# A change to a kernel

A Trainium2 kernel in Tile for eight cores. Each change is traced through the code before it is run; then its result is given, and at the end why.

## The reference

~~~python
import numpy as np
import jax
import jax.numpy as jnp
def _softmax(x, axis=-1):
    return jax.nn.softmax(x, axis=axis)
def _gelu(x):
    return jax.nn.gelu(x, approximate=True)
def _silu(x):
    return jax.nn.silu(x)
def _sigmoid(x):
    return jax.nn.sigmoid(x)
def _layernorm(x, axis=-1, eps=1e-5):
    m = jnp.mean(x, axis=axis, keepdims=True)
    v = jnp.var(x, axis=axis, keepdims=True)
    return (x - m) / jnp.sqrt(v + eps)
def _scatter_add(tgt, idx, src, axis=0):
    return tgt.at[idx].add(src)
def _segment_sum(src, seg, n):
    return jax.ops.segment_sum(src, seg, n)
kernel_name = 'mk_conv_seq_d1_conv_nchw256_8f67ee'
def setup_float32(seed: int = 0):
    np.random.seed(seed)
    _w = jnp.asarray
    def _rec_inputs():
        import jax
        import jax.numpy as jnp
        _gk = jax.random.key(0)
        x = 7.22e-05 + 1 * jax.random.normal(jax.random.fold_in(_gk, 1), (32, 256, 32, 32), jnp.float32)
        return x
    x = _rec_inputs()
    def _L0_conv_setup():
        import jax, jax.numpy as jnp
        import numpy as np
        GROUPS = 8
        EPS = 1e-05
        def _group_norm(x, w, b):
            B, C, H, W = x.shape
            xr = x.reshape(B, GROUPS, C // GROUPS, H, W)
            mean = xr.mean(axis=(2, 3, 4), keepdims=True)
            var = xr.var(axis=(2, 3, 4), keepdims=True)
            h = (xr - mean) * jax.lax.rsqrt(var + EPS)
            h = h.reshape(B, C, H, W)
            return h * w[None, :, None, None] + b[None, :, None, None]
        key = jax.random.key(0)
        ks = jax.random.split(key, 4)
        B, C, H, W = (32, 256, 32, 32)
        x = jax.random.normal(ks[0], (B, C, H, W), dtype=jnp.float32)
        norm_w = jnp.ones((C,), dtype=jnp.float32)
        norm_b = jnp.zeros((C,), dtype=jnp.float32)
        qkv_w = jax.random.normal(ks[1], (3 * C, C), dtype=jnp.float32) * (1.0 / np.sqrt(C))
        qkv_b = jnp.zeros((3 * C,), dtype=jnp.float32)
        proj_w = jax.random.normal(ks[2], (C, C), dtype=jnp.float32) * (1.0 / np.sqrt(C))
        proj_b = jnp.zeros((C,), dtype=jnp.float32)
        return {'x': x, 'norm_w': norm_w, 'norm_b': norm_b, 'qkv_w': qkv_w, 'qkv_b': qkv_b, 'proj_w': proj_w, 'proj_b': proj_b}
    _L0_conv_all = _L0_conv_setup()
    _L0_conv_in = {k: v for k, v in _L0_conv_all.items() if k in ('norm_w', 'norm_b', 'qkv_w', 'qkv_b', 'proj_w', 'proj_b', )}
    del _L0_conv_all
    return {
        "x": x,
        "L0_conv_norm_w": _L0_conv_in["norm_w"],
        "L0_conv_norm_b": _L0_conv_in["norm_b"],
        "L0_conv_qkv_w": _L0_conv_in["qkv_w"],
        "L0_conv_qkv_b": _L0_conv_in["qkv_b"],
        "L0_conv_proj_w": _L0_conv_in["proj_w"],
        "L0_conv_proj_b": _L0_conv_in["proj_b"],
    }
def reference_float32(x, L0_conv_norm_w, L0_conv_norm_b, L0_conv_qkv_w, L0_conv_qkv_b, L0_conv_proj_w, L0_conv_proj_b):
    import jax
    import jax.numpy as jnp
    def _L0_conv_ref(x, norm_w, norm_b, qkv_w, qkv_b, proj_w, proj_b):
        import jax, jax.numpy as jnp
        import numpy as np
        GROUPS = 8
        EPS = 1e-05
        def _group_norm(x, w, b):
            B, C, H, W = x.shape
            xr = x.reshape(B, GROUPS, C // GROUPS, H, W)
            mean = xr.mean(axis=(2, 3, 4), keepdims=True)
            var = xr.var(axis=(2, 3, 4), keepdims=True)
            h = (xr - mean) * jax.lax.rsqrt(var + EPS)
            h = h.reshape(B, C, H, W)
            return h * w[None, :, None, None] + b[None, :, None, None]
        B, C, H, W = x.shape
        h = _group_norm(x, norm_w, norm_b)
        qkv = jnp.einsum('bchw,oc->bohw', h, qkv_w) + qkv_b[None, :, None, None]
        q, k, v = jnp.split(qkv, 3, axis=1)
        N = H * W
        q = q.reshape(B, C, N).transpose(0, 2, 1)
        k = k.reshape(B, C, N)
        v = v.reshape(B, C, N).transpose(0, 2, 1)
        scale = C ** (-0.5)
        attn = jax.nn.softmax(jnp.einsum('bqc,bck->bqk', q, k) * scale, axis=-1)
        h = jnp.einsum('bqk,bkc->bqc', attn, v)
        h = h.transpose(0, 2, 1).reshape(B, C, H, W)
        h = jnp.einsum('bchw,oc->bohw', h, proj_w) + proj_b[None, :, None, None]
        return x + h
    def _gn(v, G=32, eps=1e-5):
        B_, C_, H_, W_ = v.shape
        g = v.reshape(B_, G, C_ // G, H_, W_)
        m = jnp.mean(g, axis=(2, 3, 4), keepdims=True)
        s = jnp.var(g, axis=(2, 3, 4), keepdims=True)
        return ((g - m) / jnp.sqrt(s + eps)).reshape(v.shape)
    def _ln_c(v, eps=1e-6):
        m = jnp.mean(v, axis=1, keepdims=True)
        s = jnp.var(v, axis=1, keepdims=True)
        return (v - m) / jnp.sqrt(s + eps)
    def _ln_t(v, eps=1e-5):
        m = jnp.mean(v, axis=-1, keepdims=True)
        s = jnp.var(v, axis=-1, keepdims=True)
        return (v - m) / jnp.sqrt(s + eps)
    def _to_tokens(v):
        B_, C_, H_, W_ = v.shape
        return v.reshape(B_, C_, H_ * W_).transpose(0, 2, 1)
    def _from_tokens(t, like):
        B_, C_, H_, W_ = like.shape
        return t.transpose(0, 2, 1).reshape(B_, C_, H_, W_)
    x = _L0_conv_ref(x, L0_conv_norm_w, L0_conv_norm_b, L0_conv_qkv_w, L0_conv_qkv_b, L0_conv_proj_w, L0_conv_proj_b)
    return x
_drawn_inputs = setup_float32
def setup_float32(seed=0):
    import zlib
    import numpy as np
    out = dict(_drawn_inputs(seed))
    spreads = {'L0_conv_norm_w': (1.0, 0.2),
     'L0_conv_norm_b': (0.0, 0.1),
     'L0_conv_qkv_b': (0.0, 0.1),
     'L0_conv_proj_b': (0.0, 0.1)}
    factors = {}
    for name, (base, spread) in spreads.items():
        noise = np.random.default_rng([zlib.crc32(name.encode()), seed]).standard_normal(out[name].shape)
        drawn = base * np.exp(spread * noise) if base else spread * noise
        out[name] = jnp.asarray(drawn.astype(out[name].dtype))
    for name, factor in factors.items():
        out[name] = (out[name] * factor).astype(out[name].dtype)
    return out
def setup_inputs():
    return {k: jnp.asarray(v).astype(jnp.bfloat16) for k, v in setup_float32(0).items()}
def reference(**inputs):
    out = reference_float32(**{k: v.astype(jnp.float32) for k, v in inputs.items()})
    return jax.tree.map(lambda v: v.astype(jnp.bfloat16), out)
~~~

## The kernel

This version passes the check below.

~~~python
import itertools
from concourse import mybir
from concourse import bass
from concourse.libnrt import PhysicalAddress, get_dma_mask_from_physical, logical_to_physical_core_id
from concourse.masks import make_identity
BF = mybir.dt.bfloat16
F32 = mybir.dt.float32
ALU = mybir.AluOpType
ACTF = mybir.ActivationFunctionType
ENG = mybir.EngineType
NB = 4
BLOCKS = [(b, q, 512) for b in range(NB - 1) for q in (0, 512)]
BLOCKS += [(NB - 1, q, 256) for q in range(0, 1024, 256)]
NCH = len(BLOCKS)
WHOLE = 3
CHUNKS = [c for n in range(NCH) for c in ([(n, (0, 1))] if n < WHOLE else [(n, (0,)), (n, (1,))])]
LN_SAFE = 40.0
def input_shard_spec():
    return {}
def target_of(arm):
    rank = arm.logical % 8
    pa = PhysicalAddress.from_phys(
        logical_to_physical_core_id(arm.logical - rank, arm.node_id_4), node_id=arm.node_id_4
    )
    return rank, pa
def kernel(tc, ins, outs):
    nc = tc.nc
    x = ins["x"].rearrange("b c h w -> b c (h w)")
    out = outs[0].rearrange("b c h w -> b c (h w)")
    with (
        tc.sbuf_pool(name="big", bufs=1) as big,
        tc.sbuf_pool(name="work", bufs=2) as work,
        tc.psum_pool(name="ps", bufs=2) as ps,
        tc.manual_schedule(engines={ENG.PE, ENG.Activation, ENG.DVE, ENG.Pool, ENG.SP}),
    ):
        land = [big.tile([128, 7, 2, nq] if n < WHOLE else [128, 2, 7, nq], BF, name=f"land{n}") for n, (_, _, nq) in enumerate(BLOCKS)]
        xt = [big.tile([128, 2, 1024], BF, name=f"xt{b}") for b in range(NB)]
        wqkv = big.tile([128, 6, 256], BF, name="wqkv")
        wp = big.tile([128, 2, 256], BF, name="wp")
        vrow = big.tile([14, 128], BF, name="vrow")
        nc.scalar.preload_act_table_set("natural_log_exp_and_others")
        for arm in tc.SwitchCoreId([ENG.SP, ENG.Activation], n=128):
            src = x[arm.logical % 8 * NB].rearrange("(h p) n -> p h n", p=128)
            nc.sync.dma_start(out=xt[0][:, 0:1], in_=src[:, 0:1])
            for i in range(2):
                nc.scalar.dma_start(out=xt[0][:, 1:2, i * 512:(i + 1) * 512], in_=src[:, 1:2, i * 512:(i + 1) * 512])
        def load_vec(eng, r0, name):
            src = ins[name].rearrange("(t p) -> t p", p=128)
            eng.dma_start(out=vrow[r0:r0 + src.shape[0], :], in_=src)
        load_vec(nc.sync, 0, "L0_conv_norm_w")
        nc.sync.dma_start(out=wqkv[:], in_=ins["L0_conv_qkv_w"].rearrange("(t p) c -> p t c", p=128))
        nc.sync.dma_start(out=wp[:], in_=ins["L0_conv_proj_w"].rearrange("(t p) c -> p t c", p=128))
        warm = big.tile([128, 512], BF, name="warm")
        nc.vector.memset(warm[:], 0.0)
        ident = big.tile([128, 128], BF, name="ident")
        make_identity(nc, ident[:])
        load_vec(nc.gpsimd, 2, "L0_conv_norm_b")
        load_vec(nc.gpsimd, 4, "L0_conv_qkv_b")
        load_vec(nc.gpsimd, 10, "L0_conv_proj_b")
        G = big.tile([128, 128], F32, name="G")
        nc.vector.memset(G[:], 0.0)
        for g in range(4):
            nc.vector.memset(G[32 * g:32 * g + 32, 32 * g:32 * g + 32], 1.0 / 32)
        ones = big.tile([128, 128], BF, name="ones")
        nc.gpsimd.memset(ones[:], 1.0)
        spare = work.tile([128, 8, 512], BF, name="P", tag="P")
        junk = spare[:, 0:2, :].rearrange("p a n -> p (a n)")
        mine = big.tile([128, NCH], F32, name="mine")
        flags = big.tile([128, 7, NCH], F32, name="flags")
        nc.gpsimd.memset(flags[:], 0.0)
        def mm_tile(dt=F32, n=512):
            return ps.tile([128, n], dt, name="mm", tag="mm", bufs=4)
        def sp_tile(dt=F32, n=2 * 512):
            return ps.tile([128, n], dt, name="sp", tag="sp", bufs=2)
        wps = sp_tile(F32, 512)
        def warm_up(k):
            for _ in range(2 * k):
                nc.tensor.matmul(wps[:, 0:256], lhsT=warm[:, 0:128], rhs=warm[:, 0:256], start=True, stop=True)
        warm_up(9)
        M32 = big.tile([128, 2, 256], F32, name="M32")
        Mbf = big.tile([128, 2, 256], BF, name="Mbf")
        W32 = big.tile([128, 2, 256], F32, name="W32")
        Wbf = big.tile([128, 2, 256], BF, name="Wbf")
        wpT = big.tile([128, 2, 256], BF, name="wpT")
        vec = big.tile([128, 12], F32, name="vec")
        vecb = big.tile([128, 12], BF, name="vecb")
        cst = big.tile([128, 4], F32, name="cst")
        vt = [big.tile([128, 8, 256], BF, name=f"vt{i}") for i in range(2)]
        state = [dict() for _ in range(NB)]
        late = []
        def flush():
            todo = sorted(late, key=lambda t: t[0])
            late.clear()
            for _, f in todo:
                f()
        def stats_dve(b, h):
            s = state[b]
            if "mv" not in s:
                s["mv"] = work.tile([128, 2, 2], F32, name="mv", tag="mv")
            st = work.tile([128, 2, 6], F32, name="st", tag="st")
            ag = work.tile([128, 2], F32, name="ag", tag="ag")
            for i in range(2):
                nc.vector.bn_stats(st[:, i, :], xt[b][:, h, i * 512:(i + 1) * 512])
            nc.vector.bn_aggr(ag[:], st[:].rearrange("p a s -> p (a s)"))
            nc.vector.tensor_copy(s["mv"][:, 0, h:h + 1], ag[:, 0:1])
            nc.vector.scalar_tensor_tensor(s["mv"][:, 1, h:h + 1], ag[:, 0:1], ag[:, 0:1], ag[:, 1:2],
                                           op0=ALU.mult, op1=ALU.add)
        def stats_act(b, h):
            s = state[b]
            if "mv" not in s:
                s["mv"] = work.tile([128, 2, 2], F32, name="mv", tag="mv")
            nc.scalar.activation(junk, xt[b][:, h, :], ACTF.Identity, scale=1.0 / 1024,
                                 accum_out=s["mv"][:, 0, h:h + 1])
            nc.scalar.activation(junk, xt[b][:, h, :], ACTF.Square, scale=1.0 / 32,
                                 accum_out=s["mv"][:, 1, h:h + 1])
        def group(b):
            s = state[b]
            gps = mm_tile(F32, 4)
            nc.tensor.matmul(gps[:], lhsT=G[:], rhs=s["mv"][:].rearrange("p s h -> p (s h)"), start=True, stop=True)
            v2 = work.tile([128, 2], F32, name="v2", tag="v2")
            r = work.tile([128, 2], F32, name="r", tag="r")
            a = work.tile([128, 2], F32, name="a", tag="a")
            gm = work.tile([128, 2], F32, name="gm", tag="gm")
            mb = work.tile([128, 2], BF, name="mb", tag="mb")
            nc.vector.tensor_copy(gm[:], gps[:, 0:2])
            nc.vector.tensor_mul(v2[:], gm[:], gm[:])
            nc.vector.scalar_tensor_tensor(v2[:], gps[:, 2:4], 1e-5, v2[:], op0=ALU.add, op1=ALU.subtract)
            nc.scalar.activation(v2[:], v2[:], ACTF.Ln)
            nc.scalar.activation(r[:], v2[:], ACTF.Exp, scale=-0.5)
            nc.gpsimd.tensor_copy(mb[:], gm[:])
            nc.gpsimd.tensor_tensor(a[:], r[:], vec[:, 0:2], op=ALU.mult)
            s.update(r=r, a=a, mb=mb)
        def scale_one(b, key, src, urgent=False):
            s = state[b]
            s[key] = dst = work.tile([128, 2, 256], BF, name=key, tag=key)
            for h in range(2):
                if urgent:
                    nc.vector.tensor_scalar(dst[:, h, :], src[:, h, :], s["r"][:, h:h + 1], vec[:, h:h + 1],
                                            op0=ALU.mult, op1=ALU.mult)
                else:
                    eng = nc.vector if key == "Mb" else nc.gpsimd
                    eng.tensor_scalar_mul(dst[:, h, :], src[:, h, :], s["a"][:, h:h + 1])
        def offset(b, key, w, k):
            s = state[b]
            ups = mm_tile(F32, 2)
            for h in range(2):
                for c in range(2):
                    nc.tensor.matmul(ups[:, h:h + 1], lhsT=s[w][:, c, h * 128:(h + 1) * 128],
                                     rhs=s["mb"][:, c:c + 1], start=(c == 0), stop=(c == 1))
            s[key] = u = work.tile([128, 2], F32, name=key, tag=key, bufs=3)
            nc.vector.tensor_sub(u[:], cst[:, 2 * k:2 * k + 2], ups[:])
            if k == 0:
                nc.vector.tensor_mul(u[:], u[:], s["a"][:])
        def proj_t(b, q, h):
            s = state[b]
            if "t" not in s:
                s["t"] = work.tile([128, 2, 1024], BF, name="t", tag="t")
            p = mm_tile()
            for c in range(2):
                nc.tensor.matmul(p[:], lhsT=s["Mb"][:, c, h * 128:(h + 1) * 128],
                                 rhs=xt[b][:, c, q * 512:(q + 1) * 512], start=(c == 0), stop=(c == 1))
            return p
        def evac_t(b, q, h, p):
            s = state[b]
            dst = s["t"][:, h, q * 512:(q + 1) * 512]
            if h:
                nc.vector.tensor_scalar(dst, p[:], s["a"][:, h:h + 1], s["ut"][:, h:h + 1],
                                        op0=ALU.mult, op1=ALU.add)
            else:
                nc.scalar.activation(dst, p[:], ACTF.Identity, scale=s["a"][:, h:h + 1], bias=s["ut"][:, h:h + 1])
        def proj_v(b, j):
            s = state[b]
            p = mm_tile()
            for jj in range(2):
                for c in range(2):
                    nc.tensor.matmul(p[:, jj * 256:(jj + 1) * 256],
                                     lhsT=xt[b][:, c, (2 * j + jj) * 128:(2 * j + jj + 1) * 128],
                                     rhs=s["Wb"][:, c, :], start=(c == 0), stop=(c == 1))
            dst = vt[b % 2][:, 2 * j:2 * j + 2, :]
            copy = nc.vector.tensor_copy if j % 2 else nc.scalar.copy
            late.append((0, lambda: copy(dst, p[:].rearrange("p (j n) -> p j n", j=2))))
        blk = [dict() for _ in range(NCH)]
        def scores(n):
            b, q0, nq = BLOCKS[n]
            s = state[b]
            P = work.tile([128, 8, nq], BF, name="P", tag="P")
            A = work.tile([128, 2, nq], BF, name="A", tag="A")
            D = work.tile([128, nq], BF, name="D", tag="D")
            blk[n].update(P=P, D=D)
            def add(k):
                if k == 1:
                    nc.vector.tensor_add(A[:], P[:, 0:2, :], P[:, 2:4, :])
                else:
                    nc.vector.tensor_add(A[:], A[:], P[:, 2 * k:2 * k + 2, :])
                if k == 3:
                    nc.vector.tensor_add(D[:], A[:, 0, :], A[:, 1, :])
            g = 1024 // nq
            for k in range(8 // g):
                sp = sp_tile()
                for jj in range(g):
                    j = g * k + jj
                    for c in range(2):
                        nc.tensor.matmul(sp[:, jj * nq:(jj + 1) * nq], lhsT=xt[b][:, c, j * 128:(j + 1) * 128],
                                         rhs=s["t"][:, c, q0:q0 + nq], start=(c == 0), stop=(c == 1))
                flush()
                nc.scalar.activation(P[:, g * k:g * k + g, :], sp[:].rearrange("p (j n) -> p j n", j=g),
                                     ACTF.Exp, scale=1.0 / 16)
                for m in range(g * k // 2, g * (k + 1) // 2):
                    if m:
                        late.append((1, lambda m=m: add(m)))
                yield
        def attend(n, cc):
            b, q0, nq = BLOCKS[n]
            P, D = blk[n]["P"], blk[n]["D"]
            og = work.tile([128, 2, nq], BF, name="og", tag="og", bufs=3)
            rz = work.tile([128, 512], F32, name="rz", tag="rz")
            blk[n]["og"] = og
            def invert(zb):
                ln = work.tile([128, 512], F32, name="ln", tag="ln")
                nc.scalar.activation(ln[:, 0:nq], zb[:, 0:nq], ACTF.Ln)
                nc.scalar.activation(rz[:, 0:nq], ln[:, 0:nq], ACTF.Exp, scale=-1.0)
                late.append((3, lambda: nc.vector.tensor_reduce(
                    mine[:, n:n + 1], ln[:, 0:nq], axis=mybir.AxisListType.X, op=ALU.max, apply_absolute_value=True)))
            def finish(h, p):
                o = work.tile([128, 512], F32, name="o", tag="o")
                nc.vector.tensor_mul(o[:, 0:nq], p[:, 0:nq], rz[:, 0:nq])
                nc.vector.scalar_tensor_tensor(og[:, h, :], o[:, 0:nq], state[b]["uo"][:, h:h + 1],
                                               xt[b][:, h, q0:q0 + nq], op0=ALU.add, op1=ALU.add)
                hs = next(hs for m, hs in CHUNKS if m == n and h in hs)
                if h == hs[-1]:
                    ship(n, hs, cc)
            last = n == NCH - 1
            av = []
            for h in range(2):
                p = mm_tile()
                av.append(p)
                for jq in range(2):
                    for j in range(4 * jq, 4 * jq + 4):
                        nc.tensor.matmul(p[:, 0:nq], lhsT=vt[b % 2][:, j, h * 128:(h + 1) * 128], rhs=P[:, j, :],
                                         start=(j == 0), stop=(j == 7))
                    if (h, jq) == ((1, 0) if last else (0, 1)):
                        zb = mm_tile()
                        nc.tensor.matmul(zb[:, 0:nq], lhsT=ones[:], rhs=D[:], start=True, stop=True)
                        late.append((0, lambda zb=zb: invert(zb)))
                    if (h, jq) == ((1, 0) if last else (0, 1)):
                        late.append((2, lambda p=av[0]: finish(0, p)))
                    elif h == jq == 1:
                        late.append((2, lambda p=p: finish(1, p)))
                    yield
        def ship(n, hs, cc):
            b, q0, nq = BLOCKS[n]
            og, sem = blk[n]["og"], cc.sems[CHUNKS.index((n, hs))]
            h0, h1 = hs[0], hs[-1] + 1
            whole = len(hs) == 2
            nc.sync.dma_start(out=out[b, h0 * 128:h1 * 128, q0:q0 + nq].rearrange("(h p) n -> p h n", p=128),
                              in_=og[:, h0:h1, :])
            for arm in tc.SwitchCoreId([ENG.Pool, ENG.SP], n=128):
                rank, pa = target_of(arm)
                if rank:
                    cc.remote_dma(
                        land[n][:, rank - 1] if whole else land[n][:, h0, rank - 1],
                        og[:] if whole else og[:, h0, :], remote_sem=sem, pid=pa.pnc, routing_id=pa.rid,
                        dma_engine_mask=get_dma_mask_from_physical(arm.pa.phys, pa.phys),
                    )
                else:
                    if n == 0:
                        cc.wait_entry_barrier(synchronizes=[*(t[:] for t in land), flags[:]])
                    tot = 0
                    for r in range(1, 8):
                        src = logical_to_physical_core_id(arm.logical + r, arm.node_id_4)
                        tot += get_dma_mask_from_physical(src, arm.pa.phys).bit_count()
                    cc.wait_inc(sem, tot, acquire=[land[n][:] if whole else land[n][:, h0]])
                    dst = out.rearrange("(r b) (h p) n -> b h p r n", b=NB, p=128)
                    for h in hs:
                        nc.sync.dma_start(out=dst[b, h, :, 1:8, q0:q0 + nq], in_=land[n][:, :, h] if whole else land[n][:, h])
        def ship_flags(cc):
            for arm in tc.SwitchCoreId([ENG.Pool], n=128):
                rank, pa = target_of(arm)
                if rank:
                    cc.remote_dma(
                        flags[:, rank - 1], mine[:], remote_sem=cc.sems[len(CHUNKS)], pid=pa.pnc, routing_id=pa.rid,
                        dma_engine_mask=get_dma_mask_from_physical(arm.pa.phys, pa.phys),
                    )
                else:
                    tot = 0
                    for r in range(1, 8):
                        src = logical_to_physical_core_id(arm.logical + r, arm.node_id_4)
                        tot += get_dma_mask_from_physical(src, arm.pa.phys).bit_count()
                    cc.wait_inc(cc.sems[len(CHUNKS)], tot, acquire=[flags[:]])
        def run(*streams):
            todo = [[0, k, g] for k, g in streams]
            first = todo[0]
            while todo:
                st = min(todo, key=lambda t: (t[0] + (0.1 if t is first else 0.5)) / t[1])
                st[0] += 1
                if next(st[2], "end") == "end" or st[0] == st[1]:
                    for _ in st[2]:
                        pass
                    todo.remove(st)
        with tc.collective(replica_groups=[list(range(8))], shared_outs=[*(t[:] for t in land), flags[:]], sems=len(CHUNKS) + 1) as cc:
            stats_act(0, 0)
            stats_dve(0, 1)
            for b in range(1, NB):
                nc.vector.memset(xt[b][:, 0:2, 0:1], 0.0)
            for arm in tc.SwitchCoreId([ENG.SP], n=128):
                for b in range(1, NB):
                    nc.sync.dma_start(out=xt[b][:], in_=x[arm.logical % 8 * NB + b].rearrange("(h p) n -> p h n", p=128))
            mps = sp_tile(F32, 512)
            for h in range(2):
                for o in range(2):
                    nc.tensor.matmul(mps[:, h * 256:(h + 1) * 256], lhsT=wqkv[:, o, h * 128:(h + 1) * 128],
                                     rhs=wqkv[:, 2 + o, :], start=(o == 0), stop=(o == 1))
            nc.scalar.copy(Mbf[:], mps[:, 0:512].rearrange("p (h n) -> p h n", h=2))
            nc.scalar.copy(M32[:], mps[:, 0:512].rearrange("p (h n) -> p h n", h=2))
            vps = mm_tile(BF, 16)
            nc.tensor.transpose(vps[:, 0:12], vrow[0:12, :], ident[0:12, 0:12])
            nc.vector.tensor_copy(vec[:], vps[:, 0:12])
            nc.gpsimd.tensor_copy(vecb[:], vec[:])
            group(0)
            warm_up(1)
            tps = mm_tile(BF)
            for o in range(2):
                for t in range(2):
                    nc.tensor.transpose(tps[:, o * 256 + t * 128:o * 256 + (t + 1) * 128],
                                        wp[:, t, o * 128:(o + 1) * 128], ident[:])
            warm_up(2)
            cps = mm_tile(F32, 2)
            for h in range(2):
                hs = slice(h * 128, (h + 1) * 128)
                for o in range(2):
                    nc.tensor.matmul(cps[:, h:h + 1], lhsT=wqkv[:, 2 + o, hs], rhs=vecb[:, 4 + o:5 + o],
                                     start=(o == 0), stop=False)
                for c in range(2):
                    nc.tensor.matmul(cps[:, h:h + 1], lhsT=Mbf[:, c, hs], rhs=vecb[:, 2 + c:3 + c],
                                     start=False, stop=(c == 1))
            warm_up(2)
            nc.vector.tensor_copy(wpT[:], tps[:].rearrange("p (h n) -> p h n", h=2))
            scale_one(0, "Mb", M32, True)
            nc.vector.tensor_copy(cst[:, 0:2], cps[:])
            offset(0, "ut", "Mb", 0)
            p00 = proj_t(0, 0, 0)
            p01 = proj_t(0, 0, 1)
            evac_t(0, 0, 0, p00)
            evac_t(0, 0, 1, p01)
            gw = mm_tile()
            for h in range(2):
                for o in range(2):
                    nc.tensor.matmul(gw[:, h * 256:(h + 1) * 256], lhsT=wqkv[:, 4 + o, h * 128:(h + 1) * 128],
                                     rhs=wpT[:, o, :], start=(o == 0), stop=(o == 1))
            p10 = proj_t(0, 1, 0)
            p11 = proj_t(0, 1, 1)
            nc.vector.tensor_copy(W32[:], gw[:].rearrange("p (h n) -> p h n", h=2))
            evac_t(0, 1, 0, p10)
            scale_one(0, "Wb", W32, True)
            evac_t(0, 1, 1, p11)
            nc.gpsimd.tensor_copy(Wbf[:], W32[:])
            def const_v():
                cps = mm_tile(F32, 2)
                for h in range(2):
                    hs = slice(h * 128, (h + 1) * 128)
                    for o in range(2):
                        nc.tensor.matmul(cps[:, h:h + 1], lhsT=wpT[:, o, hs], rhs=vecb[:, 8 + o:9 + o],
                                         start=(o == 0), stop=False)
                    for c in range(2):
                        nc.tensor.matmul(cps[:, h:h + 1], lhsT=Wbf[:, c, hs], rhs=vecb[:, 2 + c:3 + c],
                                         start=False, stop=(c == 1))
                nc.vector.tensor_add(cst[:, 2:4], cps[:], vec[:, 10:12])
                offset(0, "uo", "Wb", 1)
                yield
            def stats(b):
                for h in range(2):
                    stats_dve(b, h)
                    yield
            def pause():
                yield
            def scales(b):
                group(b)
                yield
                scale_one(b, "Mb", M32)
                scale_one(b, "Wb", W32)
                yield
            def make_t(b):
                for q in range(2):
                    for h in range(2):
                        if q + h == 0:
                            p = proj_t(b, 0, 0)
                            offset(b, "ut", "Mb", 0)
                        else:
                            p = proj_t(b, q, h)
                        late.append((0, lambda q=q, h=h, p=p: evac_t(b, q, h, p)))
                        yield
            def make_v(b):
                for j in range(4):
                    proj_v(b, j)
                    if b and j == 1:
                        offset(b, "uo", "Wb", 1)
                    yield
            def s_len(n):
                return 8 * BLOCKS[n][2] // 1024
            for n in range(NCH):
                b, q0, nq = BLOCKS[n]
                if n == 2:
                    flush()
                streams = [(s_len(n), scores(n))]
                if n:
                    streams.append((4, attend(n - 1, cc)))
                if n == 0:
                    streams.append((5, itertools.chain(make_v(0), const_v())))
                    streams.append((3, itertools.chain(pause(), stats(1))))
                elif n == 1:
                    streams.append((7, itertools.chain(pause(), scales(1), make_t(1))))
                elif q0 == 0:
                    streams.append((4, make_v(b)))
                    if b + 1 < NB:
                        streams.append((4, itertools.chain(stats(b + 1), scales(b + 1))))
                elif q0 == 512 and b + 1 < NB:
                    streams.append((4, make_t(b + 1)))
                run(*streams)
            flush()
            for k in range(4):
                if k == 0:
                    tail = attend(NCH - 1, cc)
                next(tail)
                flush()
            ship_flags(cc)
            top = big.tile([128, 2], F32, name="top")
            safe = big.tile([128, 1], mybir.dt.int32, name="safe")
            nc.vector.tensor_reduce(top[:, 0:1], flags[:].rearrange("p r k -> p (r k)"), axis=mybir.AxisListType.X, op=ALU.max)
            nc.vector.tensor_reduce(top[:, 1:2], mine[:], axis=mybir.AxisListType.X, op=ALU.max)
            nc.vector.tensor_scalar(safe[:], top[:, 0:1], top[:, 1:2], LN_SAFE, op0=ALU.max, op1=ALU.is_le)
        def redo(b):
            xf = xt[0]
            nc.sync.dma_start(out=xf[:], in_=x[bass.ds(b, 1)].rearrange("o (h p) n -> p (o h) n", p=128))
            k = 0
            s = state[0] = dict()
            for h in range(2):
                stats_dve(k, h)
            group(k)
            scale_one(k, "Mb", M32)
            scale_one(k, "Wb", W32)
            offset(k, "ut", "Mb", 0)
            offset(k, "uo", "Wb", 1)
            for q in range(2):
                for h in range(2):
                    evac_t(k, q, h, proj_t(k, q, h))
            for j in range(4):
                proj_v(k, j)
                flush()
            with tc.For_i(0, 1024, 128) as q0:
                qs = bass.ds(q0, 128)
                sp = sp_tile()
                for g in range(2):
                    for c in range(2):
                        nc.tensor.matmul(sp[:, g * 512:(g + 1) * 512], lhsT=s["t"][:, c, qs],
                                         rhs=xf[:, c, g * 512:(g + 1) * 512], start=(c == 0), stop=(c == 1))
                m = work.tile([128, 1], F32, name="m", tag="m")
                z = work.tile([128, 1], F32, name="z", tag="z")
                nc.vector.tensor_reduce(m[:], sp[:], axis=mybir.AxisListType.X, op=ALU.max)
                nc.vector.tensor_scalar_mul(m[:], m[:], -1.0 / 16)
                both = work.tile([128, 8, 512], BF, name="P", tag="P")
                P = both[:, 0:2, :].rearrange("p a n -> p (a n)")
                PT = both[:, 2:4, :].rearrange("p a n -> p (a n)")
                nc.scalar.activation(P, sp[:], ACTF.Exp, scale=1.0 / 16, bias=m[:], accum_out=z[:])
                nc.vector.reciprocal(z[:], z[:])
                nc.vector.tensor_scalar_mul(P, P, z[:])
                pp = sp_tile(BF, 1024)
                for j in range(8):
                    nc.tensor.transpose(pp[:, j * 128:(j + 1) * 128], P[:, j * 128:(j + 1) * 128], ident[:])
                nc.scalar.copy(PT, pp[:])
                og = work.tile([128, 2, 128], BF, name="og", tag="og", bufs=3)
                for h in range(2):
                    av = mm_tile()
                    for j in range(8):
                        nc.tensor.matmul(av[:, 0:128], lhsT=vt[k % 2][:, j, h * 128:(h + 1) * 128],
                                         rhs=PT[:, j * 128:(j + 1) * 128], start=(j == 0), stop=(j == 7))
                    nc.vector.scalar_tensor_tensor(og[:, h, :], av[:, 0:128], s["uo"][:, h:h + 1], xf[:, h, qs],
                                                   op0=ALU.add, op1=ALU.add)
                nc.sync.dma_start(out=out[bass.ds(b, 1), :, qs].rearrange("o (h p) n -> p (o h) n", p=128), in_=og[:])
        ok = nc.values_load(safe[0:1, 0:1], min_val=0, max_val=1)
        with tc.If(ok == 0, preferred_fallthrough_block=False):
            with tc.For_i(0, NB * 8, 1) as b:
                redo(b)
~~~

## The check

Each version is built for the chip and then run in the instruction-level simulator with its race detector on. The run must end, and the outputs must be finite and agree with the reference within bounds. A version can fail by a data race, a semaphore race, a deadlock, NaN or inf, wrong values, a read of memory that it has not written, or a refusal by the build. The simulator fills memory that was never written with NaN and refuses most reads of bytes that still belong to an earlier tile. Tile gives a tile its slot at its first write; tiles of one tag take their slots in the order in which the code first writes them, while other ready work may be reordered; a deadlock over slots is found when the kernel is built.

## Change 1, to the kernel above

~~~diff
--- before.py
+++ after.py
@@ -12,7 +12,8 @@
 BLOCKS = [(b, q, 512) for b in range(NB - 1) for q in (0, 512)]
 BLOCKS += [(NB - 1, q, 256) for q in range(0, 1024, 256)]
 NCH = len(BLOCKS)
-WHOLE = 3
+WHOLE = 8
+OWN_SEM = 7
 CHUNKS = [c for n in range(NCH) for c in ([(n, (0, 1))] if n < WHOLE else [(n, (0,)), (n, (1,))])]
 LN_SAFE = 40.0
 def input_shard_spec():
@@ -33,7 +34,14 @@
         tc.psum_pool(name="ps", bufs=2) as ps,
         tc.manual_schedule(engines={ENG.PE, ENG.Activation, ENG.DVE, ENG.Pool, ENG.SP}),
     ):
-        land = [big.tile([128, 7, 2, nq] if n < WHOLE else [128, 2, 7, nq], BF, name=f"land{n}") for n, (_, _, nq) in enumerate(BLOCKS)]
+        land = [big.tile([128, 7, 2, nq] if n < WHOLE else [128, 2, 7, nq], BF, name=f"land{n}") for n, (_, _, nq) in enumerate(BLOCKS[:-1])]
+        nq = BLOCKS[-1][2]
+        tail0 = big.tile([128, 7, nq], BF, name="tail0")
+        tail1 = big.tile([128, 7, nq + 2 * NCH], BF, name="tail1")
+        last0 = big.tile([128, nq], BF, name="last0")
+        last1 = big.tile([128, nq + 2 * NCH], BF, name="last1")
+        flags = tail1[:, :, nq:].bitcast(F32)
+        mine = last1[:, nq:].bitcast(F32)
         xt = [big.tile([128, 2, 1024], BF, name=f"xt{b}") for b in range(NB)]
         wqkv = big.tile([128, 6, 256], BF, name="wqkv")
         wp = big.tile([128, 2, 256], BF, name="wp")
@@ -65,9 +73,7 @@
         nc.gpsimd.memset(ones[:], 1.0)
         spare = work.tile([128, 8, 512], BF, name="P", tag="P")
         junk = spare[:, 0:2, :].rearrange("p a n -> p (a n)")
-        mine = big.tile([128, NCH], F32, name="mine")
-        flags = big.tile([128, 7, NCH], F32, name="flags")
-        nc.gpsimd.memset(flags[:], 0.0)
+        nc.gpsimd.memset(flags, 0.0)
         def mm_tile(dt=F32, n=512):
             return ps.tile([128, n], dt, name="mm", tag="mm", bufs=4)
         def sp_tile(dt=F32, n=2 * 512):
@@ -192,7 +198,7 @@
                     nc.vector.tensor_add(A[:], P[:, 0:2, :], P[:, 2:4, :])
                 else:
                     nc.vector.tensor_add(A[:], A[:], P[:, 2 * k:2 * k + 2, :])
-                if k == 3:
+                if k == (1 if n == NCH - 1 else 3):
                     nc.vector.tensor_add(D[:], A[:, 0, :], A[:, 1, :])
             g = 1024 // nq
             for k in range(8 // g):
@@ -206,30 +212,44 @@
                 nc.scalar.activation(P[:, g * k:g * k + g, :], sp[:].rearrange("p (j n) -> p j n", j=g),
                                      ACTF.Exp, scale=1.0 / 16)
                 for m in range(g * k // 2, g * (k + 1) // 2):
-                    if m:
+                    if m and (n < NCH - 1 or m == 1):
                         late.append((1, lambda m=m: add(m)))
                 yield
         def attend(n, cc):
             b, q0, nq = BLOCKS[n]
             P, D = blk[n]["P"], blk[n]["D"]
-            og = work.tile([128, 2, nq], BF, name="og", tag="og", bufs=3)
+            last = n == NCH - 1
+            if last:
+                og = [last0[:], last1[:, 0:nq]]
+            else:
+                og = work.tile([128, 2, nq], BF, name="og" if n < OWN_SEM else f"og{n}", tag="og" if n < OWN_SEM else f"og{n}",
+                               bufs=3 if n < OWN_SEM else 1)
+                blk[n]["og"] = og
+                og = [og[:, 0, :], og[:, 1, :]]
             rz = work.tile([128, 512], F32, name="rz", tag="rz")
-            blk[n]["og"] = og
             def invert(zb):
                 ln = work.tile([128, 512], F32, name="ln", tag="ln")
                 nc.scalar.activation(ln[:, 0:nq], zb[:, 0:nq], ACTF.Ln)
                 nc.scalar.activation(rz[:, 0:nq], ln[:, 0:nq], ACTF.Exp, scale=-1.0)
-                late.append((3, lambda: nc.vector.tensor_reduce(
+                late.append((1 if last else 3, lambda: nc.vector.tensor_reduce(
                     mine[:, n:n + 1], ln[:, 0:nq], axis=mybir.AxisListType.X, op=ALU.max, apply_absolute_value=True)))
             def finish(h, p):
                 o = work.tile([128, 512], F32, name="o", tag="o")
                 nc.vector.tensor_mul(o[:, 0:nq], p[:, 0:nq], rz[:, 0:nq])
-                nc.vector.scalar_tensor_tensor(og[:, h, :], o[:, 0:nq], state[b]["uo"][:, h:h + 1],
+                nc.vector.scalar_tensor_tensor(og[h], o[:, 0:nq], state[b]["uo"][:, h:h + 1],
                                                xt[b][:, h, q0:q0 + nq], op0=ALU.add, op1=ALU.add)
                 hs = next(hs for m, hs in CHUNKS if m == n and h in hs)
                 if h == hs[-1]:
                     ship(n, hs, cc)
-            last = n == NCH - 1
+            def row_sums():
+                zb = mm_tile()
+                parts = [D[:], *(P[:, j, :] for j in range(4, 8))] if last else [D[:]]
+                for i, part in enumerate(parts):
+                    nc.tensor.matmul(zb[:, 0:nq], lhsT=ones[:], rhs=part, start=(i == 0), stop=(i == len(parts) - 1))
+                late.append((0, lambda: invert(zb)))
+            if last:
+                row_sums()
+                flush()
             av = []
             for h in range(2):
                 p = mm_tile()
@@ -238,55 +258,48 @@
                     for j in range(4 * jq, 4 * jq + 4):
                         nc.tensor.matmul(p[:, 0:nq], lhsT=vt[b % 2][:, j, h * 128:(h + 1) * 128], rhs=P[:, j, :],
                                          start=(j == 0), stop=(j == 7))
-                    if (h, jq) == ((1, 0) if last else (0, 1)):
-                        zb = mm_tile()
-                        nc.tensor.matmul(zb[:, 0:nq], lhsT=ones[:], rhs=D[:], start=True, stop=True)
-                        late.append((0, lambda zb=zb: invert(zb)))
-                    if (h, jq) == ((1, 0) if last else (0, 1)):
-                        late.append((2, lambda p=av[0]: finish(0, p)))
+                    if h == 0 and jq == 1:
+                        if not last:
+                            row_sums()
+                        late.append((2, lambda p=p: finish(0, p)))
                     elif h == jq == 1:
                         late.append((2, lambda p=p: finish(1, p)))
                     yield
         def ship(n, hs, cc):
             b, q0, nq = BLOCKS[n]
-            og, sem = blk[n]["og"], cc.sems[CHUNKS.index((n, hs))]
+            sem = cc.sems[CHUNKS.index((n, hs))]
             h0, h1 = hs[0], hs[-1] + 1
-            whole = len(hs) == 2
-            nc.sync.dma_start(out=out[b, h0 * 128:h1 * 128, q0:q0 + nq].rearrange("(h p) n -> p h n", p=128),
-                              in_=og[:, h0:h1, :])
+            if n == NCH - 1:
+                src, dst = ((last0[:], tail0[:]), (last1[:], tail1[:]))[h0]
+                mine_out, lands = src[:, 0:nq].rearrange("p (h n) -> p h n", h=1), [dst[:, :, 0:nq]]
+            else:
+                og = blk[n]["og"]
+                src, dst = (og[:], land[n][:]) if n < WHOLE else (og[:, h0, :], land[n][:, h0])
+                mine_out = og[:, h0:h1, :]
+                lands = [land[n][:, :, h] if n < WHOLE else land[n][:, h] for h in hs]
+            (nc.sync if n < NCH - 2 else nc.scalar).dma_start(
+                out=out[b, h0 * 128:h1 * 128, q0:q0 + nq].rearrange("(h p) n -> p h n", p=128), in_=mine_out)
             for arm in tc.SwitchCoreId([ENG.Pool, ENG.SP], n=128):
                 rank, pa = target_of(arm)
                 if rank:
-                    cc.remote_dma(
-                        land[n][:, rank - 1] if whole else land[n][:, h0, rank - 1],
-                        og[:] if whole else og[:, h0, :], remote_sem=sem, pid=pa.pnc, routing_id=pa.rid,
-                        dma_engine_mask=get_dma_mask_from_physical(arm.pa.phys, pa.phys),
-                    )
+                    mask = get_dma_mask_from_physical(arm.pa.phys, pa.phys)
+                    done = cc.sems[len(CHUNKS)] if n >= OWN_SEM else None
+                    cc.remote_dma(dst[:, rank - 1], src, remote_sem=sem, pid=pa.pnc, routing_id=pa.rid,
+                                  dma_engine_mask=mask, local_sem=done)
+                    if done is not None:
+                        cc.wait_inc(done, mask.bit_count(), acquire_for_writing=[src],
+                                    block_collective=(n, hs) == CHUNKS[-1])
                 else:
                     if n == 0:
-                        cc.wait_entry_barrier(synchronizes=[*(t[:] for t in land), flags[:]])
+                        cc.wait_entry_barrier(synchronizes=[*(t[:] for t in land), tail0[:], tail1[:]])
                     tot = 0
                     for r in range(1, 8):
-                        src = logical_to_physical_core_id(arm.logical + r, arm.node_id_4)
-                        tot += get_dma_mask_from_physical(src, arm.pa.phys).bit_count()
-                    cc.wait_inc(sem, tot, acquire=[land[n][:] if whole else land[n][:, h0]])
-                    dst = out.rearrange("(r b) (h p) n -> b h p r n", b=NB, p=128)
-                    for h in hs:
-                        nc.sync.dma_start(out=dst[b, h, :, 1:8, q0:q0 + nq], in_=land[n][:, :, h] if whole else land[n][:, h])
-        def ship_flags(cc):
-            for arm in tc.SwitchCoreId([ENG.Pool], n=128):
-                rank, pa = target_of(arm)
-                if rank:
-                    cc.remote_dma(
-                        flags[:, rank - 1], mine[:], remote_sem=cc.sems[len(CHUNKS)], pid=pa.pnc, routing_id=pa.rid,
-                        dma_engine_mask=get_dma_mask_from_physical(arm.pa.phys, pa.phys),
-                    )
-                else:
-                    tot = 0
-                    for r in range(1, 8):
-                        src = logical_to_physical_core_id(arm.logical + r, arm.node_id_4)
-                        tot += get_dma_mask_from_physical(src, arm.pa.phys).bit_count()
-                    cc.wait_inc(cc.sems[len(CHUNKS)], tot, acquire=[flags[:]])
+                        peer = logical_to_physical_core_id(arm.logical + r, arm.node_id_4)
+                        tot += get_dma_mask_from_physical(peer, arm.pa.phys).bit_count()
+                    cc.wait_inc(sem, tot, acquire=[dst])
+                    for h, t in zip(hs, lands):
+                        nc.sync.dma_start(out=out.rearrange("(r b) (h p) n -> b h p r n", b=NB, p=128)[b, h, :, 1:8, q0:q0 + nq],
+                                          in_=t)
         def run(*streams):
             todo = [[0, k, g] for k, g in streams]
             first = todo[0]
@@ -297,7 +310,7 @@
                     for _ in st[2]:
                         pass
                     todo.remove(st)
-        with tc.collective(replica_groups=[list(range(8))], shared_outs=[*(t[:] for t in land), flags[:]], sems=len(CHUNKS) + 1) as cc:
+        with tc.collective(replica_groups=[list(range(8))], shared_outs=[*(t[:] for t in land), tail0[:], tail1[:]], sems=len(CHUNKS) + 1) as cc:
             stats_act(0, 0)
             stats_dve(0, 1)
             for b in range(1, NB):
@@ -415,18 +428,22 @@
                         streams.append((4, itertools.chain(stats(b + 1), scales(b + 1))))
                 elif q0 == 512 and b + 1 < NB:
                     streams.append((4, make_t(b + 1)))
-                run(*streams)
+                if n < NCH - 1:
+                    run(*streams)
+            S, A = scores(NCH - 1), attend(NCH - 2, cc)
+            for g in (S, A, S, A):
+                next(g)
             flush()
-            for k in range(4):
-                if k == 0:
-                    tail = attend(NCH - 1, cc)
-                next(tail)
+            for _ in A:
+                pass
+            for _ in S:
+                pass
+            for _ in attend(NCH - 1, cc):
                 flush()
-            ship_flags(cc)
             top = big.tile([128, 2], F32, name="top")
             safe = big.tile([128, 1], mybir.dt.int32, name="safe")
-            nc.vector.tensor_reduce(top[:, 0:1], flags[:].rearrange("p r k -> p (r k)"), axis=mybir.AxisListType.X, op=ALU.max)
-            nc.vector.tensor_reduce(top[:, 1:2], mine[:], axis=mybir.AxisListType.X, op=ALU.max)
+            nc.vector.tensor_reduce(top[:, 0:1], flags, axis=mybir.AxisListType.XY, op=ALU.max)
+            nc.vector.tensor_reduce(top[:, 1:2], mine, axis=mybir.AxisListType.X, op=ALU.max)
             nc.vector.tensor_scalar(safe[:], top[:, 0:1], top[:, 1:2], LN_SAFE, op0=ALU.max, op1=ALU.is_le)
         def redo(b):
             xf = xt[0]
~~~

### Trace

1. Hunks in order.
- `WHOLE = 8`, `OWN_SEM = 7`: the chunk list and the semaphore indices.
- `land9` becomes `tail0`, `tail1`; `last0`, `last1` are new send sources. `flags` and `mine` become float32 views of the last 20 bf16 columns.
- The memset of `flags` goes to the view.
- `scores`: block 9 runs only `add(1)` and forms `D` there.
- `attend`: `og` becomes two slices, with tags `og7` and `og8`. `row_sums` is new, and block 9 runs it first.
- `ship`: new sources and landings, ACT queue for n >= 8, `local_sem` and a wait from n = 7. `ship_flags` is removed.
- `shared_outs` is updated, block 9 is interleaved by hand, and the reduce goes over `XY`.

2. Chunks. n = 0..7 give one each and n = 8, 9 give two each, so 12 in all. `sems=len(CHUNKS) + 1` gives 13, indices 0 to 12. Chunk (0,(0,1)) uses 0, (7,(0,1)) uses 7, (8,(0,)) uses 8 and (9,(1,)) uses 11. Index 12 is now only `done`. No chunk shares it.

3. Shapes of the remote copies.
- n = 0: `land[0][:]` is [128,7,2,512], `dst[:, rank - 1]` is [128,2,512], and the source `og[:]` is the same.
- n = 8: `land[8][:, h0]` is [128,7,256] and the destination row is [128,256], matching `og[:, h0, :]`.
- n = 9, h = 1: the destination is `tail1[:, rank - 1]`, 276 columns, and the source is `last1[:]`, also 276.
- `lands` entries are all [128,7,256 or 512], matching `[b, h, :, 1:8, q0:q0 + nq]`. `mine_out` for block 9 is [128,1,256], matching one half of `out`.

4. Views. `nq + 2 * NCH` = 276, so 20 bf16 columns are 10 float32 values. They start at byte 512, and the row pitch of `tail1` is 552 bytes. Both are multiples of 4, so the Trainium skill's element alignment (SBUF) holds. `nq` is rebound later in the block loop, but the views are already built. Reducing [128,7,10] over XY gives one value per partition.

5. Does the shipped `last1` contain unwritten bytes? Columns 0..255 come from `finish(1, p)` of block 9. The tail needs `mine[:, n:n + 1]` for n = 0..9.
- Reduce 8 is queued at (3, ...) by the flush after the four `next` calls, and runs in the flush inside `attend(9)`.
- That same flush runs `invert` for block 9, which appends reduce 9 at priority 1. `late.clear()` came before the calls, so the append survives.
- The first `flush()` of `for _ in attend(NCH - 1, cc)` runs reduce 9. The ship of half 1 comes after the fourth yield.
All ten columns exist before the send.

6. Who reads `flags`? The Pool memset writes zeros before the collective, and `wait_entry_barrier` lists `tail1[:]`. On rank 0, `cc.wait_inc(sem, tot, acquire=[dst])` for chunk 11 acquires all of `tail1[:]`, including the flag columns, before the DVE reduce. Other ranks read zeros. The removed `ship_flags` took its wait with it, and chunk 11 covers the same bytes.

7. Hand interleave.
- `next(S)`: score matmuls, a flush that finishes block 8's `add(2)`, `add(3)` and hence its `D`, exp into P[0:4], and `add(1)` queued.
- `next(A)`: h = 0, j = 0..3 of block 8.
- `next(S)`: its flush runs `add(1)`, writing block 9's `D` = P0+P1+P2+P3, then exp writes P[4:8]. m = 2, 3 are filtered out.
- `next(A)`: j = 4..7, `row_sums` of block 8 reading the finished `D`, and `finish(0)` queued.
- Flush, then the rest of A queues `finish(1)`. S ends with no further work.
Block 9's row sum uses `D` plus `P[:, 4..7]`, all eight key groups once. The `start` and `stop` flags mark one group of five matmuls in one tile.

8. Slots. `mm` has four.
- Block 8 uses p0, zb and p1, and block 9 uses zb, p0 and p1. Block 8's p0 and zb are read in the flush before A resumes, p1 in the flush before block 9's p0. At most four are live.
- `rz` and `ln` have two slots: block 9's `invert` writes while block 8's are still read, and block 7's were last read in the first `next(S)` flush at the latest.
- `P` has two: P9's first write comes after `attend(7)` was drained by `run`.
- `og` keeps three for n = 0..6, and `og7` and `og8` are each used once.
No cycle of slots appears.

9. Does `done` race? On a nonzero rank, five sends (n = 7, 8/0, 8/1, 9/0, 9/1) increment semaphore 12. The Trainium skill's DMA page warns that two transfers in flight on one semaphore can satisfy a wait early. In the code, each `cc.remote_dma(... local_sem=done)` is followed at once by `cc.wait_inc(done, mask.bit_count(), ...)`. The removed `ship_flags` put both calls under an arm of Pool alone, so both can run on Pool. With the wait between them, send k+1 is issued only after send k's increments, so only one send is in flight. Rank 0 issues none. `block_collective` is true only for the last, and Pool reaches that one after the other four. The inside of that flag is not printed.

10. Can the new waits hang? A sender waits on its own transfer, which needs only rank 0's landing space, granted at entry. After n = 7, Pool has no `mb`, `a` or scaling work left outside `redo`: the last `scales` is for b = 3, issued at n = 4. The ACT-issued output for n >= 8 waits for `finish` on DVE, whose inputs `rz` and the PSUM tile come from earlier ACT and PE instructions. Nothing closes a loop.

11. Are the sources overwritten under the send? `last0`, `last1`, `og7` and `og8` are written once per range. `finish(8,1)` writes half 1 while half 0 is sent, on disjoint bytes. `top` only reads `mine`. No write meets a read.

12. SBUF bytes per partition, padded to 32.
- land: 6*14336 + 3*7168 = 107520. Tails 3584 + 3872. Last 512 + 576. Sum 116064.
- xt 16384, weights, vrow, warm, ident, G and ones 6400, M/W/wpT 7168, vt 8192. Sum 154208.
- P 16384, A 4096, D 2048, og 6144, og7/og8 2048, rz/ln/o 12288, t 8192, Mb/Wb 4096. Sum 209504.
- Small tiles about 1100, so about 210600.
The limit of about 208 KiB is about 212,800. About 2.2 KiB remain, so it fits.

13. Weighing. No fault was found. The riskiest new access is the single send of `last1[:]` with the `mine` columns, closed by reduce 9 being issued at the first `flush()` of the loop over `attend(9)`. Next is the reused `done`, closed by the wait after each send. What remains open is how `local_sem`, `acquire_for_writing` and `block_collective` are implemented, and the narrow space margin. The forecast is a pass.

Verdict before the run: it passes the check (chance of passing: 77 in 100).

### Result

The version produced NaN or inf.

~~~text
concourse.bass_interp.WorkerFailure: Worker process crashed during simulation: 3 (exit code 1)
Worker 3 raised bass_rust.NonfiniteError: last1_117 has 128 nan elements, 0.36231884057971014%
~~~

## Trying a fix

The message counts 128 NaN elements in `last1`: 128 / (128 * 276) = 0.3623 %, one bf16 per partition. Recounting `late` shows all ten `mine` columns written before `finish(1, p)` ships half 1. `mine` holds float32 maxima, and the change ships them through `last1[:]`, typed bf16. A finite float32 can have a low half whose bits 7 to 14 are all ones, which reads as a bf16 NaN. The `ones` matmul gives every partition the same row sums and so the same maximum, hence 128 at once; that this is what worker 3 met is likely. The combined copy needs a dtype in which both parts are finite. As float32, a pair of bf16 outputs takes its exponent from its finite upper half. So `last1` and `tail1` become float32 tiles, with bf16 views for the outputs; other landings hold only true bf16.

~~~diff
--- before.py
+++ after.py
@@ -38,9 +38,11 @@
         nq = BLOCKS[-1][2]
         tail0 = big.tile([128, 7, nq], BF, name="tail0")
-        tail1 = big.tile([128, 7, nq + 2 * NCH], BF, name="tail1")
+        tail1 = big.tile([128, 7, nq // 2 + NCH], F32, name="tail1")
         last0 = big.tile([128, nq], BF, name="last0")
-        last1 = big.tile([128, nq + 2 * NCH], BF, name="last1")
-        flags = tail1[:, :, nq:].bitcast(F32)
-        mine = last1[:, nq:].bitcast(F32)
+        last1 = big.tile([128, nq // 2 + NCH], F32, name="last1")
+        flags = tail1[:, :, nq // 2:]
+        mine = last1[:, nq // 2:]
+        tail1_bf = tail1[:].bitcast(BF)
+        last1_bf = last1[:].bitcast(BF)
         xt = [big.tile([128, 2, 1024], BF, name=f"xt{b}") for b in range(NB)]
         wqkv = big.tile([128, 6, 256], BF, name="wqkv")
@@ -221,5 +223,5 @@
             last = n == NCH - 1
             if last:
-                og = [last0[:], last1[:, 0:nq]]
+                og = [last0[:], last1_bf[:, 0:nq]]
             else:
                 og = work.tile([128, 2, nq], BF, name="og" if n < OWN_SEM else f"og{n}", tag="og" if n < OWN_SEM else f"og{n}",
@@ -272,5 +274,6 @@
             if n == NCH - 1:
                 src, dst = ((last0[:], tail0[:]), (last1[:], tail1[:]))[h0]
-                mine_out, lands = src[:, 0:nq].rearrange("p (h n) -> p h n", h=1), [dst[:, :, 0:nq]]
+                own, got = ((last0[:], tail0[:]), (last1_bf, tail1_bf))[h0]
+                mine_out, lands = own[:, 0:nq].rearrange("p (h n) -> p h n", h=1), [got[:, :, 0:nq]]
             else:
                 og = blk[n]["og"]
~~~

The send now reads 138 float32 values per partition: 128 pairs of finite bf16 outputs and ten finite maxima. The local output and `lands` still read only bf16 columns 0 to 255. Rows remain 552 bytes, so space, offsets and counts do not change. The new risk is a bitcast from float32 to the narrower bf16, used on whole tiles before slicing. Semaphore 12, shared by five sends, was not proven by this run. A pass is the likelier result. Chance of passing: 85 in 100.

The patched version passed the check.

The pass bears out the dtype reading; it does not show which value met the check, nor was the patched version run on a chip. The send moves the same 552 bytes per partition, so the program does the same and the patch only quiets the check. It gives up no part of the change. "bits 7 to 14 are all ones" alone may also be an infinity; a NaN needs another mantissa bit set.

## Why change 1 failed

The rule is that a finiteness check judges an access by the dtype of that access, not by the dtype the values were written in. It comes from the message and its arithmetic, and the pass agrees with it. That the read was the remote send's remains likely.

Before the change, `mine` and `flags` were float32 tiles of their own, and `ship_flags` sent them as float32, so no access split a value into halves.

On a chip only the checker objects: the Trainium skill calls the plain DMA a memcpy with a cast only where dtypes differ, and the reduce reads the same bytes as float32.

The trace in hindsight. Steps 4 and 5 left the gap. Step 4 closed the bitcast on alignment alone. Step 5 asked only "Does the shipped `last1` contain unwritten bytes?" and took written columns for finite ones. Step 3 had already noted that the source is `last1[:]`, 276 columns, and step 4 that 20 of them are ten float32 values. Together they show a bfloat16 read of float32 halves, under a check that lists NaN as a failure.

Step 9 is false. By default `cc.wait_inc` executes nothing, so it does not keep one send in flight at a time. Up to five may share `cc.sems[len(CHUNKS)]`. What protects the sources is that `last0`, `last1`, `og7` and `og8` are not rewritten once a send reads them, as step 11 says, and that the last wait has `block_collective` true and is a real Pool wait. The patched version keeps these lines.

Step 13 repeats both errors: it calls the send of `last1[:]` closed by the order of reduce 9 alone, and the reused `done` closed by a wait after each send, although only the last of those waits executes.

The write order in steps 5 and 7 and the byte sum in step 12 recount correctly.

To carry over. When a change packs float32 values into a bfloat16 tile through a bitcast view, check every access that reads the packed columns as bfloat16, a remote send of the whole tile included: under a finiteness check the low half of a finite float32 can read as a bfloat16 NaN.
